# A change to a kernel

A Trainium2 kernel in raw Bass. Each change is traced through the code before it is run; then its result is given, and at the end why.

## The inputs

From the reference program:

~~~python
kernel_name = 'mk_recurrent_d1_jaxref_r8_bbd420'
_drawn_inputs = setup_inputs
def setup_inputs(seed: int=0):
    np.random.seed(seed)
    _w = jnp.asarray
    def _L0_attn_setup():
        import jax, jax.numpy as jnp
        import numpy as np
        B, S, E, H, Dh = (2, 256, 128, 16, 64)
        key = jax.random.key(seed)
        ks = jax.random.split(key, 8)
        w = 0.02
        return {'x': jax.random.normal(ks[0], (B, S, E), jnp.float32), 'Wq': jax.random.normal(ks[1], (H, Dh, E), jnp.float32) * w, 'bq': jax.random.normal(ks[2], (H, Dh), jnp.float32) * w, 'Wk': jax.random.normal(ks[3], (H, Dh, E), jnp.float32) * w, 'bk': jax.random.normal(ks[4], (H, Dh), jnp.float32) * w, 'Wv': jax.random.normal(ks[5], (H, Dh, E), jnp.float32) * w, 'bv': jax.random.normal(ks[6], (H, Dh), jnp.float32) * w, 'proj': jax.random.normal(ks[7], (H * Dh, E), jnp.float32) * w}
    _L0_attn_in = _L0_attn_setup()
    def _L0_ffn_setup():
        import jax, jax.numpy as jnp
        import numpy as np
        INT4_QMAX = 7.0
        def simulate_quantize_int4(w):
            scale = jnp.max(jnp.abs(w)) / INT4_QMAX
            q = jnp.clip(jnp.round(w / scale), -8.0, 7.0)
            return q * scale
        key = jax.random.key(seed)
        k_x, k_w, k_bias, k_a, k_b = jax.random.split(key, 5)
        d_in, features, rank = (128, 128, 16)
        x = jax.random.normal(k_x, (4, 1024, d_in), dtype=jnp.float32)
        kernel = jax.random.normal(k_w, (d_in, features), dtype=jnp.float32)
        bias = jax.random.normal(k_bias, (features,), dtype=jnp.float32)
        a = jax.random.normal(k_a, (d_in, rank), dtype=jnp.float32) * (1.0 / np.sqrt(d_in))
        b = jax.random.normal(k_b, (rank, features), dtype=jnp.float32) * 0.01
        return {'x': x, 'kernel': kernel, 'bias': bias, 'a': a, 'b': b}
    _L0_ffn_in = _L0_ffn_setup()
    _d = {'L0_attn_x': _L0_attn_in['x'], 'L0_attn_Wq': _L0_attn_in['Wq'], 'L0_attn_bq': _L0_attn_in['bq'], 'L0_attn_Wk': _L0_attn_in['Wk'], 'L0_attn_bk': _L0_attn_in['bk'], 'L0_attn_Wv': _L0_attn_in['Wv'], 'L0_attn_bv': _L0_attn_in['bv'], 'L0_attn_proj': _L0_attn_in['proj'], 'L0_ffn_kernel': _L0_ffn_in['kernel'], 'L0_ffn_bias': _L0_ffn_in['bias'], 'L0_ffn_a': _L0_ffn_in['a'], 'L0_ffn_b': _L0_ffn_in['b']}
    _x0 = _d['L0_attn_x']
    _d['L0_attn_x'] = jax.random.normal(jax.random.fold_in(jax.random.key(seed), 1), (4, 1024, 128), dtype=_x0.dtype)
    del _x0
    return _d
def setup_inputs(seed=0):
    import zlib
    import numpy as np
    out = dict(_drawn_inputs(seed))
    spreads = {}
    factors = {'L0_attn_Wq': 8.0,
     'L0_attn_bq': 8.0,
     'L0_attn_Wk': 8.0,
     'L0_attn_bk': 8.0,
     'L0_attn_Wv': 4.568,
     'L0_attn_bv': 4.16,
     'L0_attn_proj': 3.116,
     'L0_ffn_kernel': 3.774,
     'L0_ffn_bias': 8.0,
     'L0_ffn_a': 8.0,
     'L0_ffn_b': 8.0}
    for name, (base, spread) in spreads.items():
        noise = np.random.default_rng([zlib.crc32(name.encode()), seed]).standard_normal(out[name].shape)
        drawn = base * np.exp(spread * noise) if base else spread * noise
        out[name] = jnp.asarray(drawn.astype(out[name].dtype))
    for name, factor in factors.items():
        out[name] = (out[name] * factor).astype(out[name].dtype)
    return out
~~~

## The kernel

This version passes the check below. Parts that the changes do not touch are left out, as marked.

~~~python
import math
import concourse.bass as bass
from concourse import mybir
from contextlib import ExitStack
F32 = mybir.dt.float32
F32R = mybir.dt.float32r
F16 = mybir.dt.float16
BF16 = mybir.dt.bfloat16
ALU = mybir.AluOpType
ACT = mybir.ActivationFunctionType
AX = mybir.AxisListType
P = 128
B, S, E = 4, 1024, 128
H, D = 16, 64
HP = H // 2
T = S // P
HALF = 4 * P
R = 16
EPS = 1e-5
SCALE = float(D) ** 0.5
QMAX, QMIN = 7.0, -8.0
ROUND = 1.5 * 2.0 ** 23
LOW = -3.0e38
PIECES = [[(0, 0, 4)], [(1, 1, 3), (3, 3, 1)], [(2, 2, 2)],
          [(0, 4, 4)], [(1, 4, 4)], [(2, 4, 4)], [(3, 4, 4)], [(4, 4, 4)], [(5, 5, 3), (7, 7, 1)], [(6, 6, 2)]]
NPC = len(PIECES)
FIRST_OF, LAST_OF = {0: 0, 1: 3}, {0: 2, 1: 9}
MASKED = [k for k in range(NPC) if any(j == s for j, s, _ in PIECES[k])]
MAXES = [(i, 0, P * (i + 1), True) for i in range(4)]
for _i in range(4, T):
    MAXES += [(_i, 0, HALF, False), (_i, HALF, P * (_i - 3), True)]
NMX = len(MAXES)
SPLIT_LAG = 1
LAG = 4
SLOTS = 4
PART_SLOTS = 5
SPLIT_ON_DVE = ()
GAIN = 32.0
UNITS = B * HP
BODY = range(1, 1 + B)
LOOPS = (UNITS - 1) // B
REST = range(1 + B * LOOPS, UNITS)
QK_AT = (0, 2, 5, 7)
V_AT = {"v": (8, 10), "v2": (10, 12), "v3": (12, 14)}
MAX_AT = [8 + n * 15 // (2 * NMX) for n in range(2 * NMX)]
MAXT_AT = (16, 24)
W_AT = (11, 13)
GATE_AT, SILU_AT, GATET_AT = 12, (15, 16, 18), 19
ZT_AT = (18, 25)
PROJ_AT = 27
SLOTS_A_UNIT = 2 * NPC
def unit_items(u):
    items = []
    for k in range(SLOTS_A_UNIT):
        def due(slots, this, last):
            return [(this if slot < SLOTS_A_UNIT else last, n) for n, slot in enumerate(slots)
                    if slot % SLOTS_A_UNIT == k and 0 <= (this if slot < SLOTS_A_UNIT else last) < UNITS]
        maxes = due(MAX_AT, u + 1, u) if u else [x for x in due(MAX_AT, u + 1, u) if x[0]]
        items.append(("score", u, k))
        items += [("max", *x) for x in maxes[:1]]
        for kind, lag in (("split", SPLIT_LAG), ("pv", LAG)):
            items += [(kind, *x) for x in [(u, k - lag) if k >= lag else (u - 1, SLOTS_A_UNIT + k - lag)] if x[0] >= 0]
        items += [("maxT", *x) for x in due(MAXT_AT, u + 1, u)]
        items += [("zT", *x) for x in due(ZT_AT, u, u - 1)]
        items += [("proj", *x) for x in due((PROJ_AT,), u, u - 1)]
        if u == 0:
            items += FIRST_UNIT.get(k, [])
        items += [("gate", *x) for x in due((GATE_AT,), u, u)]
        items += [("silu", *x) for x in due(SILU_AT, u, u)]
        items += [("gateT", *x) for x in due((GATET_AT,), u, u)]
        items += [("qk", *x) for x in due(QK_AT, u + 1, u)]
        for kind, at in V_AT.items():
            items += [(kind, *x) for x in due(at, u + 1, u)]
        items += [("max", *x) for x in maxes[1:]]
        if u % B == 2 and u + 2 < UNITS:
            items += [("w", *x) for x in due(W_AT, u + 2, u)]
    return items
PRE = [("stats", 0, 0), ("w", 0, 0), ("w", 0, 1), ("norm", 0, 0), ("stats", 0, 1), ("xT", 0, 0), ("xT", 0, 1)]
PRE += [("qk", 0, n) for n in range(4)] + [("v", 0, 0), ("v", 0, 1), ("v2", 0, 0), ("v2", 0, 1), ("v3", 0, 0), ("v3", 0, 1)]
PRE += [("max", 0, n) for n in range(NMX)] + [("maxT", 0, 0)]
PRE += [("norm", 0, 1), ("xT", 0, 2), ("xT", 0, 3)] + [("max", 0, n) for n in range(NMX, 2 * NMX)]
FIRST_UNIT = {2: [("stats", 0, 2)], 3: [("norm", 0, 2)], 5: [("xT", 0, 4)], 7: [("xT", 0, 5)],
              8: [("stats", 0, 3), ("gk", 0, 0)], 9: [("norm", 0, 3), ("gk", 0, 1)], 10: [("gk", 0, 2), ("xT", 0, 6)],
              11: [("gk", 0, 3), ("xT", 0, 7)]}
TAIL = [("split", UNITS - 1, 2 * NPC - n) for n in range(SPLIT_LAG, 0, -1)]
TAIL += [("pv", UNITS - 1, 2 * NPC - n) for n in range(LAG, 0, -1)]
TAIL += [("zT", UNITS - 1, 1), ("proj", UNITS - 1, 0)]
TURN_KINDS = ("qk", "v", "maxT", "zT", "proj", "w", "gate", "gateT", "xT", "gk")
TURNS = [x for x in PRE + [y for u in range(UNITS) for y in unit_items(u)] + TAIL if x[0] in TURN_KINDS]
LOOP_TURN = TURNS.index(next(x for x in unit_items(1) if x[0] in TURN_KINDS))
PERIOD = sum(x[0] in TURN_KINDS for u in BODY for x in unit_items(u))
assert PERIOD % 2 == 0
PER_PAIR = ("w",)
def attention_kernel(nc, x, Wq, bq, Wk, bk, Wv, bv, proj, kern, bias, lora_a, lora_b, out):
# ... lines 95 to 99 left out
    with ctx:
        def sb(name, shape, dt=F32):
            return ctx.enter_context(nc.sbuf_tensor(name, shape, dt))
        x_sb = sb("x_sb", [P, B * T, E])
        xn = sb("xn", [P, B * T, E])
        gate_sb = sb("gate_sb", [P, E])
        out_sb = sb("out_sb", [P, 2, E])
        xT_hi = sb("xT_hi", [P, B * S], F32R)
        xT_lo = sb("xT_lo", [P, B * S], F32R)
# ... lines 109 to 117 left out
        QA = sb("QA", [P, 2, 2, S], F32R)
        KA = sb("KA", [P, 2, 2, S], F32R)
        QB = sb("QB", [D + 1, 2, 2, S], F32R)
        KB = sb("KB", [D + 1, 2, 2, S], F32R)
        V1 = sb("V1", [P, 2, T, 2, D + 1], BF16)
        V23 = sb("V23", [P, 2, 2, T, 2, D], BF16)
        v_sb = sb("v_sb", [P, 2, HALF])
        v_rest = sb("v_rest", [P, 2, HALF])
# ... lines 126 to 129 left out
        zT = sb("zT", [P, 8, 2, D])
        mx = sb("mx", [P, 2, 12])
        neg_max = sb("neg_max", [T, 2, P], F32R)
# ... lines 133 to 137 left out
        g_bias = sb("g_bias", [P, 1])[:, :]
        g_exp = sb("g_exp", [P, P])
        g_den = sb("g_den", [P, P])
        gT = sb("gT", [P, P])
        stats = sb("stats", [P, B * T, 6])
# ... lines 143 to 153 left out
        bank = [ctx.enter_context(nc.psum_tensor(f"bank{i}", [P, HALF], F32)) for i in range(8)]
        score_ps, max_ps, z_ps, turn_ps = bank[0:2], bank[2:4], bank[4:6], bank[6:8]
        count = {}
        def sem(name, per, span=1, weight=1, lead=0):
            count[name] = (ctx.enter_context(nc.semaphore(name)), per, span, weight, lead)
            return name
# ... lines 160 to 163 left out
        turn_ready = {k: sem(f"{k}_ready", n, span=B if k in PER_PAIR else 1) for k, n in turns.items()}
        probs_ready = sem("probs_ready", 2 * NPC)
        p_hi_ready = sem("p_hi_ready", 2 * NPC)
        v1_ready = sem("v1_ready", 2)
        v2_ready = sem("v2_ready", 2)
# ... lines 169 to 172 left out
        g_abs_ready = sem("g_abs_ready", 1)
# ... lines 174 to 176 left out
        v_stored = sem("v_stored", 2)
        v_rest_ready = sem("v_rest_ready", 2)
# ... lines 179 to 189 left out
        g_steps = sem("g_steps", 5)
# ... lines 191 to 197 left out
        out_written = [sem(f"out_written{par}", 1, span=2, weight=16, lead=1) for par in range(2)]
        def by_head(ap):
            return ap.rearrange("p (t h d) -> p t h d", t=4, h=2)
        def inc(ins, name):
            ins.then_inc(count[name][0], count[name][3])
        def wait(eng, name, hp, u, n):
            s, per, span, weight, lead = count[name]
            fixed = (u // span * per + n + lead) * weight
            if isinstance(hp, int):
                assert hp == 0
                if fixed > 0:
                    eng.wait_ge(s, fixed)
            else:
                assert fixed > 0, (name, u, n)
                eng.wait_ge(s, hp * (B // span * per * weight) + fixed)
        def freed(turn):
            kind, u, n = turn
            name = {"qk": lo_ready, "v": v_stored, "maxT": neg_max_ready, "zT": zT_copied, "proj": gated,
                    "w": w_lo_ready, "gate": g_steps, "gateT": gate_stored, "xT": xT_lo_ready, "gk": gk_used}[kind]
            return name, u, n + 1
        def turn_bank(turn):
            return turn_ps[(TURNS.index(turn) - LOOP_TURN) % 2]
        def run(eng, item):
            for x in PRE + unit_items(0):
                item(0, *x)
            with eng.Fori(0, LOOPS) as hp:
                for u in BODY:
                    for x in unit_items(u):
                        item(hp, *x)
            for u in REST:
                for x in unit_items(u):
                    item(0, *x)
            for x in TAIL:
                item(0, *x)
        s_x = [ctx.enter_context(nc.semaphore(f"x_loaded{b}")) for b in range(B)]
# ... lines 233 to 235 left out
        s = {n: ctx.enter_context(nc.semaphore(n)) for n in names}
        block = ctx.enter_context(nc.Block())
        @block.sync
        def _(sp):
# ... lines 240 to 243 left out
            for b in range(1, B):
                sp.dma_start(x_sb[:, b * T:(b + 1) * T, :], x_t[:, b * T:(b + 1) * T, :]).then_inc(s_x[b], 16)
            sp.dma_start(pj[:, :].rearrange("p (c e) -> p c e", e=E), proj.rearrange("(c p) e -> p c e", p=P)).then_inc(s["pj_loaded"], 16)
            def item(hp, kind, u, n):
                par = u % 2
                if (kind, n) == ("qk", 1):
                    wait(sp, hi_ready, hp, u, 4)
                    inc(sp.dma_start(QA[D:P, par, :, :].bitcast(F32), QA[0:D, par, :, :].bitcast(F32)), qA_filled)
                elif (kind, n) == ("qk", 3):
                    wait(sp, hi_ready, hp, u, 8)
                    inc(sp.dma_start(KB[0:D, par, :, :].bitcast(F32), KA[0:D, par, :, :].bitcast(F32)), kB_filled)
                elif kind == "maxT":
                    wait(sp, neg_max_ready, hp, u, n + 1)
                    inc(sp.dma_start(QB[D:D + 1, par, n, :].bitcast(F32), neg_max[:, n, :].bitcast(F32)), max_row[n])
                elif kind == "proj":
                    wait(sp, out_ready, hp, u, 1)
                    inc(sp.dma_start(out[u % B, bass.ds((hp + u // B) * P, P), :], out_sb[:, par, :]), out_written[par])
            for name in out_written:
                sp.sem_inc(count[name][0], 16)
            run(sp, item)
            for name in out_written:
                wait(sp, name, 0, UNITS, 0)
        @block.gpsimd
        def _(pool):
            def load_pair(pair):
                for i, w in enumerate(w_rows):
                    inc(pool.dma_start(w_nat[:, i, :], w[bass.ds(pair * P, P), :]), w_loaded)
            load_pair(0)
            pool.dma_start(kw, kern).then_inc(s["gw_loaded"], 16)
            pool.dma_start(la, lora_a).then_inc(s["gw_loaded"], 16)
            pool.dma_start(lb, lora_b).then_inc(s["gw_loaded"], 16)
            pool.dma_start(g_bias, bias.rearrange("(p a) -> p a", a=1)).then_inc(s["gw_loaded"], 16)
            pool.memset(minus_half, -0.5).then_inc(s["pow_ready"], 1)
            pool.memset(ident[:, :], 0.0).then_inc(s["ident_zero"], 1)
# ... lines 278 to 284 left out
            for par in range(2):
                pool.memset(V1[:, par, :, :, D:D + 1], SCALE).then_inc(s["fixed_ready"], 1)
            pool.wait_ge(s["pow_ready"], 1)
            def item(hp, kind, u, n):
                if kind == "w" and n == 1:
                    wait(pool, turn_ready["w"], hp, u, 2)
                    load_pair((hp + u // B + 1) % HP)
                elif kind == "split" and n not in SPLIT_ON_DVE:
# ... lines 293 to 300 left out
                elif kind == "score" and n % NPC in MASKED:
                    segments = PIECES[n % NPC]
                    slot = probs[:, n % SLOTS, :].rearrange("p (t n) -> p t n", n=P)
                    diag = slot[:, 0::3, :] if len(segments) == 2 else slot[:, 0:1, :]
                    wait(pool, probs_ready, hp, u, n + 1)
                    pool.sem_inc(s["probs_seen"], 1)
                    inc(pool.affine_select(out=diag, in_=diag, compare_op=ALU.is_ge, fill=0.0, base=0,
                                           pattern=[[0, len(segments)], [1, P]], channel_multiplier=-1), masked_ready)
            run(pool, item)
            wait(pool, w_loaded, 0, UNITS, 3)
        @block.scalar
        def _(act):
            act.wait_ge(s["consts_loaded"], 48)
            def item(hp, kind, u, n):
                turn, par = (kind, u, n), u % 2
                if kind == "score":
                    wait(act, scores_ready, hp, u, n + 1)
                    wait(act, p_lo_ready, hp, u, n + 1 - SLOTS)
                    cols = P * sum(w for _, _, w in PIECES[n % NPC])
                    inc(nc.scalar.activation(probs[:, n % SLOTS, 0:cols], score_ps[n % 2][:, 0:cols], ACT.Exp,
                                             scale=1.0 / SCALE), probs_ready)
                elif kind == "split":
                    if n % NPC in MASKED:
                        wait(act, masked_ready, hp, u, n // NPC * len(MASKED) + MASKED.index(n % NPC) + 1)
                    else:
                        wait(act, probs_ready, hp, u, n + 1)
                    wait(act, probs_used, hp, u, n + 1 - PART_SLOTS)
                    cols = P * sum(w for _, _, w in PIECES[n % NPC])
                    inc(nc.scalar.activation(p_hi[:, n % PART_SLOTS, 0:cols], probs[:, n % SLOTS, 0:cols], ACT.Copy),
                        p_hi_ready)
                elif kind in ("v2", "v3"):
                    part, src, name, made = {"v2": (V1[:, par, :, :, 0:D], v_sb, v_stored, v1_ready),
                                             "v3": (V23[:, 0, par, :, :, :], v_rest, v_rest_ready, v2_ready)}[kind]
                    wait(act, name, hp, u, n + 1)
                    inc(nc.scalar.activation(part[:, 4 * n:4 * n + 4], by_head(src[:, n, :]), ACT.Copy), made)
                elif kind == "qk":
                    which, half = n // 2, n % 2
                    wait(act, turn_ready[kind], hp, u, n + 1)
                    if u % B == 0 and n == 0:
                        wait(act, w_hi_ready, hp, u, 2)
                    for h in range(2):
                        dst = (QA, KA)[which][0:D, par, h, half * HALF:(half + 1) * HALF]
                        inc(nc.scalar.activation(dst, turn_bank(turn)[h * D:(h + 1) * D, :], ACT.Identity,
                                                 bias=b_act[:, which, h:h + 1]), hi_ready)
                elif kind == "zT":
                    wait(act, turn_ready[kind], hp, u, n + 1)
                    if n == 0:
                        wait(act, turn_ready["proj"], hp, u, 0)
                    for tp in range(2):
                        row = (2 * n + tp) * 16
                        src = turn_bank(turn)[:, tp * 2 * P:(tp + 1) * 2 * P].rearrange("p (h a c) -> p c h a", h=2, c=8)
                        ins = nc.scalar.copy(zT[:, :, :, row:row + 16], src)
                    inc(ins, zT_copied)
                elif kind == "w":
                    wait(act, turn_ready[kind], hp, u, n + 1)
                    cols = slice(0, 2 * P) if n == 0 else slice(2 * P, 3 * P)
                    if n == 0:
                        wait(act, hi_ready, hp, u, 0)
                        nc.scalar.copy(b_act[:, :, :], b_all[:, :, bass.ds((hp + u // B) * 2, 2)])
                    inc(nc.scalar.activation(wT_hi[:, cols], turn_bank(turn)[:, 0:cols.stop - cols.start], ACT.Copy),
                        w_hi_ready)
                elif kind == "xT":
                    wait(act, turn_ready[kind], hp, u, n + 1)
                    inc(nc.scalar.activation(xT_hi[:, n * HALF:(n + 1) * HALF], turn_bank(turn)[:, :], ACT.Copy),
                        xT_hi_ready)
                elif kind == "gate":
                    wait(act, turn_ready[kind], hp, u, 1)
                    if u == 0:
                        act.wait_ge(s["gw_loaded"], 64)
                    wait(act, gT_ready, hp, u, 0)
                    inc(nc.scalar.activation(g_exp[:, :], turn_bank(turn)[:, 0:P], ACT.Abs, bias=g_bias), g_abs_ready)
                    wait(act, g_abs_ready, hp, u, 1)
                    inc(nc.scalar.activation(g_exp[:, :], g_exp[:, :], ACT.Exp, scale=-1.0), g_exp_ready)
                elif kind == "gateT":
                    wait(act, turn_ready[kind], hp, u, 1)
                    wait(act, gated, hp, u, 0)
                    inc(nc.scalar.copy(gate_sb[:, :], turn_bank(turn)[:, 0:E]),
                        gate_stored)
            run(act, item)
        @block.vector
        def _(dve):
            dve.sem_inc(count[gated][0], 1)
            for par in range(2):
                nc.vector.memset(KB[D:D + 1, par, :, :].bitcast(F32), 1.0).then_inc(s["fixed_ready"], 1)
            dve.wait_ge(s["causal_ready"], 1)
            step = [0]
            def then(ins):
                step[0] += 1
                ins.then_inc(s["gw_step"], 1)
                dve.wait_ge(s["gw_step"], step[0])
            def gk_part(n, ps):
                if n == 0:
                    inc(nc.vector.reduce_max(kmax_row[0:1, 0:1], ps[0:1, 0:P], AX.X), gk_used)
                elif n == 1:
                    inc(nc.vector.tensor_copy(laT, ps[0:R, 0:P]), gk_used)
                elif n == 2:
                    inc(nc.vector.tensor_scalar(kmax[:, 1:2], ps[:, 0:1], 1.0 / QMAX, None, ALU.mult), gk_used)
                    wait(dve, gk_used, 0, 0, 3)
                    then(nc.vector.reciprocal(kmax[:, 2:3], kmax[:, 1:2]))
                    then(nc.vector.tensor_scalar(kw_q, kw, kmax[:, 2:3], None, ALU.mult))
                    then(nc.vector.tensor_scalar(kw_q, kw_q, ROUND, -ROUND, ALU.add, ALU.add))
                    then(nc.vector.tensor_scalar(kw_q, kw_q, QMIN, QMAX, ALU.max, ALU.min))
                else:
                    inc(nc.vector.scalar_tensor_tensor(out=kw_sum, in0=kw_q, scalar=kmax[:, 1:2], in1=ps[:, 0:P],
                                                       op0=ALU.mult, op1=ALU.add), gk_used)
                    wait(dve, gk_used, 0, 0, 4)
                    then(nc.vector.tensor_copy(gw_hi[:, :], kw_sum))
                    nc.vector.tensor_tensor(out=gw_lo[:, :], in0=kw_sum, in1=gw_hi[:, :].bitcast(F32), op=ALU.subtract
                                            ).then_inc(s["gw_ready"], 1)
            def row_max(hp, u, n):
                h, (i, _, keys, diagonal) = n // NMX, MAXES[n % NMX]
                col = i if diagonal else T + i - 4
                ps = max_ps[n % 2][:, 0:keys]
                if n % NMX == 0:
                    wait(dve, turn_ready["maxT"], hp, u, h + 1 - 2)
                wait(dve, maxes_ready, hp, u, n + 1)
                if diagonal:
                    dve.sem_inc(s["max_seen"], 1)
                    ins = nc.vector.tensor_tensor_reduce(out=ps, in0=ps, in1=causal[:, HALF - keys:HALF], scale=1.0,
                                                         scalar=LOW, op0=ALU.add, op1=ALU.max,
                                                         accum_out=mx[:, h, col:col + 1])
                else:
                    ins = nc.vector.reduce_max(mx[:, h, col:col + 1], ps, AX.X)
                inc(ins, maxes_used)
                if n % NMX == NMX - 1:
                    wait(dve, maxes_used, hp, u, n + 1)
                    inc(nc.vector.tensor_tensor(out=mx[:, h, 4:8], in0=mx[:, h, 4:8], in1=mx[:, h, 8:12], op=ALU.max),
                        mx_ready)
            def store_z(hp, u, h, half):
                ps = z_ps[half][:, 0:4 * (D + 1)].rearrange("p (t c) -> p t c", t=4)
                n = h * 2 + half + 1
                wait(dve, probs_used, hp, u, h * NPC + LAST_OF[half] + 1)
                inc(nc.vector.reciprocal(rden[:, half, :], ps[:, :, D]), rden_ready)
                if h == 0:
                    wait(dve, turn_ready["zT"], hp, u, half + 1 - 2)
                wait(dve, rden_ready, hp, u, n)
                for tp in range(2):
                    ins = nc.vector.tensor_tensor(
                        out=z[:, 2 * half + tp, h, :].rearrange("p (c d) -> p c d", c=2),
                        in0=ps[:, 2 * tp:2 * tp + 2, 0:D],
                        in1=rden[:, half, 2 * tp:2 * tp + 2].unsqueeze(2).to_broadcast([P, 2, D]), op=ALU.mult)
                inc(ins, z_stored)
            def item(hp, kind, u, n):
                turn, par = (kind, u, n), u % 2
                if kind == "stats":
                    dve.wait_ge(s_x[n], 16)
                    for t in range(n * T, (n + 1) * T):
                        nc.vector.bn_stats(stats[:, t, :], x_sb[:, t, :]).then_inc(s["stats_done"], 1)
                    for t in range(n * T, (n + 1) * T):
                        dve.wait_ge(s["stats_done"], t + 1)
                        nc.vector.bn_aggr(mv[:, t, :], stats[:, t, :]).then_inc(s["mv_done"], 1)
                    dve.wait_ge(s["mv_done"], (n + 1) * T)
                    nc.vector.tensor_scalar(mv[:, n * T:(n + 1) * T, 1], mv[:, n * T:(n + 1) * T, 1], EPS, None,
                                            ALU.add).then_inc(s["var_eps_done"], 1)
                    if n == B - 1:
                        dve.wait_ge(s["gw_loaded"], 64)
                        nc.vector.tensor_reduce(kmax[:, 0:1], kw, AX.X, ALU.max, apply_absolute_value=True
                                                ).then_inc(s["kmax_ready"], 1)
                elif kind == "norm":
                    dve.wait_ge(s["rstd_done"], n + 1)
                    for t in range(n * T, (n + 1) * T):
                        nc.vector.tensor_scalar(xn[:, t, :], x_sb[:, t, :], mv[:, t, 0:1], mv[:, t, 1:2],
                                                ALU.subtract, ALU.mult).then_inc(s["xn_done"], 1)
                elif kind == "xT":
                    cols = slice(n * HALF, (n + 1) * HALF)
                    wait(dve, xT_hi_ready, hp, u, n + 1)
                    inc(nc.vector.tensor_tensor(out=xT_lo[:, cols], in0=turn_bank(turn)[:, :],
                                                in1=xT_hi[:, cols].bitcast(F32), op=ALU.subtract), xT_lo_ready)
                elif kind == "gk":
                    wait(dve, turn_ready[kind], hp, u, n + 1)
                    gk_part(n, turn_bank(turn))
                elif kind == "pv" and n % NPC in (LAST_OF[0], LAST_OF[1]):
                    store_z(hp, u, n // NPC, int(n % NPC == LAST_OF[1]))
                elif kind == "max":
                    row_max(hp, u, n)
                elif kind == "qk":
                    which, half = n // 2, n % 2
                    cols = slice(half * HALF, (half + 1) * HALF)
                    wait(dve, hi_ready, hp, u, 2 * (n + 1))
                    if u % B == 0 and n == 0:
                        wait(dve, w_lo_ready, hp, u, 2)
                    for h in range(2):
                        hi = (QA, KA)[which][0:D, par, h, cols]
                        lo = (QB[0:D, par, h, cols], KA[D:P, par, h, cols])[which]
                        ins = nc.vector.scalar_tensor_tensor(out=lo, in0=turn_bank(turn)[h * D:(h + 1) * D, :],
                                                             scalar=b_dve[:, which, h:h + 1], in1=hi.bitcast(F32),
                                                             op0=ALU.add, op1=ALU.subtract)
                    inc(ins, lo_ready)
                elif kind == "v":
                    wait(dve, turn_ready[kind], hp, u, n + 1)
                    wait(dve, v1_ready, hp, u, n + 1 - 2)
                    inc(nc.vector.tensor_tensor(
                        out=v_sb[:, n, :].rearrange("p (t c) -> p t c", t=4),
                        in0=turn_bank(turn)[:, :].rearrange("p (t c) -> p t c", t=4),
                        in1=bv_cur[:, :].unsqueeze(1).to_broadcast([P, 4, P]), op=ALU.add), v_stored)
                elif kind == "v2":
                    wait(dve, v1_ready, hp, u, n + 1)
                    inc(nc.vector.tensor_tensor(out=by_head(v_rest[:, n, :]), in0=by_head(v_sb[:, n, :]),
                                                in1=V1[:, par, 4 * n:4 * n + 4, :, 0:D], op=ALU.subtract),
                        v_rest_ready)
                elif kind == "v3":
                    wait(dve, v2_ready, hp, u, n + 1)
                    inc(nc.vector.tensor_tensor(out=V23[:, 1, par, 4 * n:4 * n + 4, :, :],
                                                in0=by_head(v_rest[:, n, :]),
                                                in1=V23[:, 0, par, 4 * n:4 * n + 4, :, :], op=ALU.subtract), v3_ready)
                elif kind == "split" and n in SPLIT_ON_DVE:
                    cols = P * sum(w for _, _, w in PIECES[n % NPC])
                    wait(dve, p_hi_ready, hp, u, n + 1)
                    wait(dve, p_lo_ready, hp, u, n)
                    inc(nc.vector.tensor_tensor(out=p_lo[:, n % PART_SLOTS, 0:cols], in0=probs[:, n % SLOTS, 0:cols],
                                                in1=p_hi[:, n % PART_SLOTS, 0:cols], op=ALU.subtract), p_lo_ready)
                elif kind == "maxT":
                    wait(dve, turn_ready[kind], hp, u, n + 1)
                    wait(dve, max_row[n], hp, u, 0)
                    inc(nc.vector.tensor_scalar(neg_max[:, n, :], turn_bank(turn)[0:T, 0:P], -1.0, SCALE * math.log(GAIN),
                                                ALU.mult, ALU.add), neg_max_ready)
                elif kind == "proj":
                    wait(dve, turn_ready[kind], hp, u, 1)
                    wait(dve, gate_stored, hp, u, 1)
                    wait(dve, out_written[par], hp, u, 0)
                    inc(nc.vector.tensor_tensor(out=out_sb[:, par, :], in0=turn_bank(turn)[:, 0:E],
                                                in1=gate_sb[:, :], op=ALU.mult), gated)
                    wait(dve, gated, hp, u, 1)
                    inc(nc.vector.tensor_tensor(out=out_sb[:, par, :], in0=out_sb[:, par, :],
                                                in1=x_sb[:, bass.ds(u % B * T + hp + u // B, 1), :], op=ALU.add),
                        out_ready)
                elif kind == "w":
                    cols = slice(0, 2 * P) if n == 0 else slice(2 * P, 3 * P)
                    pair = hp + u // B
                    if n == 0:
                        wait(dve, v_stored, hp, u - 1, 2)
                        nc.vector.tensor_copy(b_dve[:, :, :], b_all[:, :, bass.ds(pair * 2, 2)])
                        nc.vector.tensor_copy(bv_cur[:, :], bv_all[:, bass.ds(pair * P, P)])
                    wait(dve, w_hi_ready, hp, u, n + 1)
                    inc(nc.vector.tensor_tensor(out=wT_lo[:, cols], in0=turn_bank(turn)[:, 0:cols.stop - cols.start],
                                                in1=wT_hi[:, cols].bitcast(F32), op=ALU.subtract), w_lo_ready)
                elif kind == "gate":
                    wait(dve, g_abs_ready, hp, u, 1)
                    wait(dve, turn_ready["gateT"], hp, u, 0)
                    inc(nc.vector.tensor_scalar(gT[:, :], turn_bank(turn)[:, 0:P], g_bias, None, ALU.add), g_steps)
                elif kind == "silu":
                    if n == 0:
                        wait(dve, g_exp_ready, hp, u, 1)
                        inc(nc.vector.tensor_scalar(g_den[:, :], g_exp[:, :], 1.0, None, ALU.add), g_steps)
                        wait(dve, g_steps, hp, u, 2)
                        inc(nc.vector.scalar_tensor_tensor(out=g_exp[:, :], in0=gT[:, :], scalar=0.0, in1=g_exp[:, :],
                                                           op0=ALU.is_ge, op1=ALU.max), g_steps)
                    elif n == 1:
                        inc(nc.vector.reciprocal(g_den[:, :], g_den[:, :]), g_steps)
                    else:
                        wait(dve, g_steps, hp, u, 4)
                        inc(nc.vector.tensor_tensor(out=gT[:, :], in0=gT[:, :], in1=g_exp[:, :], op=ALU.mult), g_steps)
                        wait(dve, g_steps, hp, u, 5)
                        inc(nc.vector.tensor_tensor(out=gT[:, :], in0=gT[:, :], in1=g_den[:, :], op=ALU.mult),
                            gT_ready)
            dve.wait_ge(s["consts_loaded"], 48)
            run(dve, item)
        @block.tensor
        def _(pe):
            mm = nc.tensor.matmul
            pe.wait_ge(s["ident_ready"], 1)
            def three(out, w_hi, w_lo, m_hi, m_lo, **kw):
                mm(out, w_hi, m_hi, start=True, stop=False, **kw)
                mm(out, w_hi, m_lo, start=False, stop=False, **kw)
                return mm(out, w_lo, m_hi, start=False, stop=True, **kw)
            def item(hp, kind, u, n):
                turn, b, par = (kind, u, n), u % B, u % 2
                if kind == "score":
                    h, k = n // NPC, n % NPC
# ... lines 570 to 616 left out
                elif kind == "max":
                    h, (i, key0, keys, _) = n // NMX, MAXES[n % NMX]
                    if n in (0, 4):
                        wait(pe, lo_ready, hp, u, 4 if n else 3)
                    if n == 0:
                        wait(pe, qA_filled, hp, u, 1)
# ... lines 623 to 625 left out
                elif kind in TURN_KINDS:
                    if TURNS.index(turn) >= 2:
                        name, before, at = freed(TURNS[TURNS.index(turn) - 2])
                        wait(pe, name, hp, before, at)
                    ps = turn_bank(turn)
                    if kind == "qk":
# ... lines 632 to 696 left out
_INS = ["L0_attn_x", "L0_attn_Wq", "L0_attn_bq", "L0_attn_Wk", "L0_attn_bk", "L0_attn_Wv", "L0_attn_bv",
        "L0_attn_proj", "L0_ffn_kernel", "L0_ffn_bias", "L0_ffn_a", "L0_ffn_b"]
def kernel(**inputs):
# ... lines 700 to 705 left out
    for name in _INS:
        a = _np.ascontiguousarray(inputs[name])
        arrays[f"in_{name}_dram"] = a
        args.append(nc.dram_tensor(f"in_{name}_dram", a.shape, _mybir.dt.from_np(a.dtype), kind="ExternalInput").ap())
    args.append(nc.dram_tensor("out_dram", (B, S, E), _mybir.dt.float32, kind="ExternalOutput").ap())
# ... lines 711 to 714 left out
~~~

## The check

Each version is built for the chip and then run in the instruction-level simulator with its race detector on. The run must end, and the outputs must be finite and agree with the reference within bounds. A version can fail by a data race, a semaphore race, a deadlock, NaN or inf, wrong values, a read of memory that it has not written, or a refusal by the build. The simulator fills memory that was never written with NaN and refuses most reads of bytes that still belong to an earlier tile.

## Change 1, to the kernel above

~~~diff
--- before.py
+++ after.py
@@ -40,51 +40,52 @@
 BODY = range(1, 1 + B)
 LOOPS = (UNITS - 1) // B
 REST = range(1 + B * LOOPS, UNITS)
-QK_AT = (0, 2, 5, 7)
-V_AT = {"v": (8, 10), "v2": (10, 12), "v3": (12, 14)}
+SLOTS_A_UNIT = 2 * NPC
+TIMES = [
+    ("maxT", (16, 24), 1), ("neg_max", (17, 25), 1),
+    ("zT", (18, 25), 0), ("zT_copy", (19, 26), 0),
+    ("proj", (27,), 0), ("out", (28,), 0),
+    ("gate", (12,), 0), ("g_exp", (13,), 0), ("g_y", (14,), 0),
+    ("silu", (17, 20, 21), 0), ("gateT", (22,), 0), ("gate_copy", (23,), 0),
+    ("z", (7, 14, 17, 24), 0),
+    ("qk", (0, 2, 5, 7), 1), ("qk_lo", (1, 3, 6, 8), 1),
+    ("v", (8, 10), 1), ("v_add", (9, 11), 1), ("v1", (10, 12), 1),
+    ("v_rest", (11, 13), 1), ("v2", (12, 14), 1), ("v3", (13, 15), 1),
+]
 MAX_AT = [8 + n * 15 // (2 * NMX) for n in range(2 * NMX)]
-MAXT_AT = (16, 24)
-W_AT = (11, 13)
-GATE_AT, SILU_AT, GATET_AT = 12, (15, 16, 18), 19
-ZT_AT = (18, 25)
-PROJ_AT = 27
-SLOTS_A_UNIT = 2 * NPC
+W_AT = (12, 14)
 def unit_items(u):
     items = []
+    def due(slots, ahead):
+        found = [(u + ahead - slot // SLOTS_A_UNIT, n) for n, slot in enumerate(slots) if slot % SLOTS_A_UNIT == k]
+        return [x for x in found if 0 <= x[0] < UNITS]
     for k in range(SLOTS_A_UNIT):
-        def due(slots, this, last):
-            return [(this if slot < SLOTS_A_UNIT else last, n) for n, slot in enumerate(slots)
-                    if slot % SLOTS_A_UNIT == k and 0 <= (this if slot < SLOTS_A_UNIT else last) < UNITS]
-        maxes = due(MAX_AT, u + 1, u) if u else [x for x in due(MAX_AT, u + 1, u) if x[0]]
+        maxes = [x for x in due(MAX_AT, 1) if x[0]]
         items.append(("score", u, k))
         items += [("max", *x) for x in maxes[:1]]
-        for kind, lag in (("split", SPLIT_LAG), ("pv", LAG)):
-            items += [(kind, *x) for x in [(u, k - lag) if k >= lag else (u - 1, SLOTS_A_UNIT + k - lag)] if x[0] >= 0]
-        items += [("maxT", *x) for x in due(MAXT_AT, u + 1, u)]
-        items += [("zT", *x) for x in due(ZT_AT, u, u - 1)]
-        items += [("proj", *x) for x in due((PROJ_AT,), u, u - 1)]
+        items += [("split", *x) for x in due([n + SPLIT_LAG for n in range(SLOTS_A_UNIT)], 0)]
+        items += [("pv", *x) for x in due([n + LAG for n in range(SLOTS_A_UNIT)], 0)]
+        for kind, slots, ahead in TIMES:
+            items += [(kind, *x) for x in due(slots, ahead)]
         if u == 0:
             items += FIRST_UNIT.get(k, [])
-        items += [("gate", *x) for x in due((GATE_AT,), u, u)]
-        items += [("silu", *x) for x in due(SILU_AT, u, u)]
-        items += [("gateT", *x) for x in due((GATET_AT,), u, u)]
-        items += [("qk", *x) for x in due(QK_AT, u + 1, u)]
-        for kind, at in V_AT.items():
-            items += [(kind, *x) for x in due(at, u + 1, u)]
         items += [("max", *x) for x in maxes[1:]]
-        if u % B == 2 and u + 2 < UNITS:
-            items += [("w", *x) for x in due(W_AT, u + 2, u)]
+        if u % B == 2 and u + 2 < UNITS and k in W_AT:
+            items.append(("w", u + 2, W_AT.index(k)))
     return items
 PRE = [("stats", 0, 0), ("w", 0, 0), ("w", 0, 1), ("norm", 0, 0), ("stats", 0, 1), ("xT", 0, 0), ("xT", 0, 1)]
-PRE += [("qk", 0, n) for n in range(4)] + [("v", 0, 0), ("v", 0, 1), ("v2", 0, 0), ("v2", 0, 1), ("v3", 0, 0), ("v3", 0, 1)]
-PRE += [("max", 0, n) for n in range(NMX)] + [("maxT", 0, 0)]
+for _n in range(4):
+    PRE += [("qk", 0, _n), ("qk_lo", 0, _n)]
+PRE += [(kind, 0, n) for kind in ("v", "v_add", "v1", "v_rest", "v2", "v3") for n in range(2)]
+PRE += [("max", 0, n) for n in range(NMX)] + [("maxT", 0, 0), ("neg_max", 0, 0)]
 PRE += [("norm", 0, 1), ("xT", 0, 2), ("xT", 0, 3)] + [("max", 0, n) for n in range(NMX, 2 * NMX)]
 FIRST_UNIT = {2: [("stats", 0, 2)], 3: [("norm", 0, 2)], 5: [("xT", 0, 4)], 7: [("xT", 0, 5)],
-              8: [("stats", 0, 3), ("gk", 0, 0)], 9: [("norm", 0, 3), ("gk", 0, 1)], 10: [("gk", 0, 2), ("xT", 0, 6)],
-              11: [("gk", 0, 3), ("xT", 0, 7)]}
+              8: [("stats", 0, 3), ("gk", 0, 0)], 9: [("norm", 0, 3), ("gk", 0, 1)], 10: [("gk", 0, 2)],
+              11: [("xT", 0, 6), ("gk", 0, 3)], 13: [("xT", 0, 7)]}
 TAIL = [("split", UNITS - 1, 2 * NPC - n) for n in range(SPLIT_LAG, 0, -1)]
 TAIL += [("pv", UNITS - 1, 2 * NPC - n) for n in range(LAG, 0, -1)]
-TAIL += [("zT", UNITS - 1, 1), ("proj", UNITS - 1, 0)]
+TAIL += [(kind, UNITS - 1, n) for kind, n in (("z", 3), ("silu", 1), ("silu", 2), ("gateT", 0), ("gate_copy", 0),
+                                              ("zT", 1), ("zT_copy", 1), ("proj", 0), ("out", 0))]
 TURN_KINDS = ("qk", "v", "maxT", "zT", "proj", "w", "gate", "gateT", "xT", "gk")
 TURNS = [x for x in PRE + [y for u in range(UNITS) for y in unit_items(u)] + TAIL if x[0] in TURN_KINDS]
 LOOP_TURN = TURNS.index(next(x for x in unit_items(1) if x[0] in TURN_KINDS))
@@ -252,10 +253,10 @@
                 elif (kind, n) == ("qk", 3):
                     wait(sp, hi_ready, hp, u, 8)
                     inc(sp.dma_start(KB[0:D, par, :, :].bitcast(F32), KA[0:D, par, :, :].bitcast(F32)), kB_filled)
-                elif kind == "maxT":
+                elif kind == "neg_max":
                     wait(sp, neg_max_ready, hp, u, n + 1)
                     inc(sp.dma_start(QB[D:D + 1, par, n, :].bitcast(F32), neg_max[:, n, :].bitcast(F32)), max_row[n])
-                elif kind == "proj":
+                elif kind == "out":
                     wait(sp, out_ready, hp, u, 1)
                     inc(sp.dma_start(out[u % B, bass.ds((hp + u // B) * P, P), :], out_sb[:, par, :]), out_written[par])
             for name in out_written:
@@ -328,9 +329,9 @@
                     cols = P * sum(w for _, _, w in PIECES[n % NPC])
                     inc(nc.scalar.activation(p_hi[:, n % PART_SLOTS, 0:cols], probs[:, n % SLOTS, 0:cols], ACT.Copy),
                         p_hi_ready)
-                elif kind in ("v2", "v3"):
-                    part, src, name, made = {"v2": (V1[:, par, :, :, 0:D], v_sb, v_stored, v1_ready),
-                                             "v3": (V23[:, 0, par, :, :, :], v_rest, v_rest_ready, v2_ready)}[kind]
+                elif kind in ("v1", "v2"):
+                    part, src, name, made = {"v1": (V1[:, par, :, :, 0:D], v_sb, v_stored, v1_ready),
+                                             "v2": (V23[:, 0, par, :, :, :], v_rest, v_rest_ready, v2_ready)}[kind]
                     wait(act, name, hp, u, n + 1)
                     inc(nc.scalar.activation(part[:, 4 * n:4 * n + 4], by_head(src[:, n, :]), ACT.Copy), made)
                 elif kind == "qk":
@@ -342,13 +343,13 @@
                         dst = (QA, KA)[which][0:D, par, h, half * HALF:(half + 1) * HALF]
                         inc(nc.scalar.activation(dst, turn_bank(turn)[h * D:(h + 1) * D, :], ACT.Identity,
                                                  bias=b_act[:, which, h:h + 1]), hi_ready)
-                elif kind == "zT":
-                    wait(act, turn_ready[kind], hp, u, n + 1)
+                elif kind == "zT_copy":
+                    wait(act, turn_ready["zT"], hp, u, n + 1)
                     if n == 0:
                         wait(act, turn_ready["proj"], hp, u, 0)
                     for tp in range(2):
                         row = (2 * n + tp) * 16
-                        src = turn_bank(turn)[:, tp * 2 * P:(tp + 1) * 2 * P].rearrange("p (h a c) -> p c h a", h=2, c=8)
+                        src = turn_bank(("zT", u, n))[:, tp * 2 * P:(tp + 1) * 2 * P].rearrange("p (h a c) -> p c h a", h=2, c=8)
                         ins = nc.scalar.copy(zT[:, :, :, row:row + 16], src)
                     inc(ins, zT_copied)
                 elif kind == "w":
@@ -363,18 +364,18 @@
                     wait(act, turn_ready[kind], hp, u, n + 1)
                     inc(nc.scalar.activation(xT_hi[:, n * HALF:(n + 1) * HALF], turn_bank(turn)[:, :], ACT.Copy),
                         xT_hi_ready)
-                elif kind == "gate":
-                    wait(act, turn_ready[kind], hp, u, 1)
+                elif kind == "g_exp":
+                    wait(act, turn_ready["gate"], hp, u, 1)
                     if u == 0:
                         act.wait_ge(s["gw_loaded"], 64)
                     wait(act, gT_ready, hp, u, 0)
-                    inc(nc.scalar.activation(g_exp[:, :], turn_bank(turn)[:, 0:P], ACT.Abs, bias=g_bias), g_abs_ready)
+                    inc(nc.scalar.activation(g_exp[:, :], turn_bank(("gate", u, 0))[:, 0:P], ACT.Abs, bias=g_bias), g_abs_ready)
                     wait(act, g_abs_ready, hp, u, 1)
                     inc(nc.scalar.activation(g_exp[:, :], g_exp[:, :], ACT.Exp, scale=-1.0), g_exp_ready)
-                elif kind == "gateT":
-                    wait(act, turn_ready[kind], hp, u, 1)
+                elif kind == "gate_copy":
+                    wait(act, turn_ready["gateT"], hp, u, 1)
                     wait(act, gated, hp, u, 0)
-                    inc(nc.scalar.copy(gate_sb[:, :], turn_bank(turn)[:, 0:E]),
+                    inc(nc.scalar.copy(gate_sb[:, :], turn_bank(("gateT", u, 0))[:, 0:E]),
                         gate_stored)
             run(act, item)
         @block.vector
@@ -469,11 +470,11 @@
                 elif kind == "gk":
                     wait(dve, turn_ready[kind], hp, u, n + 1)
                     gk_part(n, turn_bank(turn))
-                elif kind == "pv" and n % NPC in (LAST_OF[0], LAST_OF[1]):
-                    store_z(hp, u, n // NPC, int(n % NPC == LAST_OF[1]))
+                elif kind == "z":
+                    store_z(hp, u, n // 2, n % 2)
                 elif kind == "max":
                     row_max(hp, u, n)
-                elif kind == "qk":
+                elif kind == "qk_lo":
                     which, half = n // 2, n % 2
                     cols = slice(half * HALF, (half + 1) * HALF)
                     wait(dve, hi_ready, hp, u, 2 * (n + 1))
@@ -482,18 +483,18 @@
                     for h in range(2):
                         hi = (QA, KA)[which][0:D, par, h, cols]
                         lo = (QB[0:D, par, h, cols], KA[D:P, par, h, cols])[which]
-                        ins = nc.vector.scalar_tensor_tensor(out=lo, in0=turn_bank(turn)[h * D:(h + 1) * D, :],
+                        ins = nc.vector.scalar_tensor_tensor(out=lo, in0=turn_bank(("qk", u, n))[h * D:(h + 1) * D, :],
                                                              scalar=b_dve[:, which, h:h + 1], in1=hi.bitcast(F32),
                                                              op0=ALU.add, op1=ALU.subtract)
                     inc(ins, lo_ready)
-                elif kind == "v":
-                    wait(dve, turn_ready[kind], hp, u, n + 1)
+                elif kind == "v_add":
+                    wait(dve, turn_ready["v"], hp, u, n + 1)
                     wait(dve, v1_ready, hp, u, n + 1 - 2)
                     inc(nc.vector.tensor_tensor(
                         out=v_sb[:, n, :].rearrange("p (t c) -> p t c", t=4),
-                        in0=turn_bank(turn)[:, :].rearrange("p (t c) -> p t c", t=4),
+                        in0=turn_bank(("v", u, n))[:, :].rearrange("p (t c) -> p t c", t=4),
                         in1=bv_cur[:, :].unsqueeze(1).to_broadcast([P, 4, P]), op=ALU.add), v_stored)
-                elif kind == "v2":
+                elif kind == "v_rest":
                     wait(dve, v1_ready, hp, u, n + 1)
                     inc(nc.vector.tensor_tensor(out=by_head(v_rest[:, n, :]), in0=by_head(v_sb[:, n, :]),
                                                 in1=V1[:, par, 4 * n:4 * n + 4, :, 0:D], op=ALU.subtract),
@@ -509,16 +510,16 @@
                     wait(dve, p_lo_ready, hp, u, n)
                     inc(nc.vector.tensor_tensor(out=p_lo[:, n % PART_SLOTS, 0:cols], in0=probs[:, n % SLOTS, 0:cols],
                                                 in1=p_hi[:, n % PART_SLOTS, 0:cols], op=ALU.subtract), p_lo_ready)
-                elif kind == "maxT":
-                    wait(dve, turn_ready[kind], hp, u, n + 1)
+                elif kind == "neg_max":
+                    wait(dve, turn_ready["maxT"], hp, u, n + 1)
                     wait(dve, max_row[n], hp, u, 0)
-                    inc(nc.vector.tensor_scalar(neg_max[:, n, :], turn_bank(turn)[0:T, 0:P], -1.0, SCALE * math.log(GAIN),
+                    inc(nc.vector.tensor_scalar(neg_max[:, n, :], turn_bank(("maxT", u, n))[0:T, 0:P], -1.0, SCALE * math.log(GAIN),
                                                 ALU.mult, ALU.add), neg_max_ready)
-                elif kind == "proj":
-                    wait(dve, turn_ready[kind], hp, u, 1)
+                elif kind == "out":
+                    wait(dve, turn_ready["proj"], hp, u, 1)
                     wait(dve, gate_stored, hp, u, 1)
                     wait(dve, out_written[par], hp, u, 0)
-                    inc(nc.vector.tensor_tensor(out=out_sb[:, par, :], in0=turn_bank(turn)[:, 0:E],
+                    inc(nc.vector.tensor_tensor(out=out_sb[:, par, :], in0=turn_bank(("proj", u, 0))[:, 0:E],
                                                 in1=gate_sb[:, :], op=ALU.mult), gated)
                     wait(dve, gated, hp, u, 1)
                     inc(nc.vector.tensor_tensor(out=out_sb[:, par, :], in0=out_sb[:, par, :],
@@ -534,10 +535,10 @@
                     wait(dve, w_hi_ready, hp, u, n + 1)
                     inc(nc.vector.tensor_tensor(out=wT_lo[:, cols], in0=turn_bank(turn)[:, 0:cols.stop - cols.start],
                                                 in1=wT_hi[:, cols].bitcast(F32), op=ALU.subtract), w_lo_ready)
-                elif kind == "gate":
+                elif kind == "g_y":
                     wait(dve, g_abs_ready, hp, u, 1)
                     wait(dve, turn_ready["gateT"], hp, u, 0)
-                    inc(nc.vector.tensor_scalar(gT[:, :], turn_bank(turn)[:, 0:P], g_bias, None, ALU.add), g_steps)
+                    inc(nc.vector.tensor_scalar(gT[:, :], turn_bank(("gate", u, 0))[:, 0:P], g_bias, None, ALU.add), g_steps)
                 elif kind == "silu":
                     if n == 0:
                         wait(dve, g_exp_ready, hp, u, 1)
~~~

### Trace

1. The diff in order.
 - A table `TIMES` replaces `QK_AT`, `V_AT`, `GATE_AT` and the others. `silu` moves from (15,16,18) to (17,20,21), `gateT` from 19 to 22, and `W_AT` from (11,13) to (12,14).
 - `due(slots, ahead)` gives unit `u + ahead - slot // 20`.
 - `PRE`, `FIRST_UNIT` and `TAIL` are rebuilt; xT 6 and 7 move later.
 - SP: the handlers become `neg_max` and `out`.
 - ACT: they become `v1`/`v2`, `zT_copy`, `g_exp` and `gate_copy`, reading banks through `turn_bank(("zT", u, n))` and the like.
 - DVE: they become `z`, `qk_lo`, `v_add`, `v_rest`, `neg_max`, `out` and `g_y`.
 - No buffer, semaphore or operand shape changes.

2. Names. Does each handler still run for its old work? DVE's old "v2" is `v_rest`, and its "v3" stays. ACT's old "v2"/"v3" are `v1`/`v2`, writing `V1` and `V23[:, 0, ...]`. PE takes its work from `TURN_KINDS`, whose members keep their names. `z` n=0..3 gives (h, half) = (0,0), (0,1), (1,0), (1,1), matching the old pv n = 2, 9, 12, 19. Nothing is handled twice or dropped.

3. Bank parity. Turns per unit: qk 4, v 2, maxT 2, zT 2, proj, gate, gateT = 13. Four units plus two w turns make 54, which is even, so `assert PERIOD % 2 == 0` holds. UNITS is 32, LOOPS 7, REST 29..31. Each body entry is preceded by maxT(next,0), then zT(u,0), in unit 0 as in unit 4, so the relative predecessors agree across trips.

4. Can a PE turn wait for a release that comes later in the common order? Each turn waits for turn i-2. Steady state by slot: qk0 at 0; gateT(u-1), qk1 at 2; maxT1 at 4; zT1(u-1), qk2 at 5; proj(u-1), qk3 at 7; v0 at 8; v1 at 10; gate and w0 at 12; w1 at 14; maxT0 at 16; zT0 at 18.
 - qk0 needs maxT0 (released at 17); gateT needs zT0 (19); qk1 needs qk0 (1); maxT1 needs gateT (3); zT1 needs qk1 (3).
 - qk2 needs maxT1, released by `neg_max` in the same slot 5, which `TIMES` lists before qk.
 - proj needs zT1 (6), qk3 needs qk2 (6). v0 needs proj, released by `out` in slot 8, listed before v.
 - v1 needs qk3 (8), gate needs v0 (9), w0 needs v1 (11). w1 needs gate, released by `g_y` at 14, listed ahead of w.
 - maxT0 and zT0 need turns released by 14.
 No cycle here.

5. Unit 0 with the extra turns: qk0, qk1, maxT1, qk2, xT4, qk3, xT5, v0, gk0, gk1, v1, gk2, xT6, gk3, gate, xT7, maxT0, zT0. The tight ones: xT4 needs maxT1 (`neg_max`, slot 5, earlier); v0 needs qk3 (`qk_lo` at 8, before v); gk1 needs v0 (`v_add` at 9, before FIRST_UNIT); xT6 needs v1 (`v_add` at 11, before it). gate needs xT6, xT7 needs gk3, maxT0 needs gate (14). xT6/7 serve batch 3, first projected for unit 3 during unit 2. norm 3 at 9 precedes them.

6. Last unit and tail. Unit 31 has no ahead work for 32. Its turns are gateT(30), maxT(31,1), zT(30,1), proj(30), gate, zT(31,0), then tail gateT, zT1, proj. Tail gateT needs gate; zT1 needs zT(31,0), copied at 19; proj needs gateT, and `gate_copy` precedes it. Slots of 20 or more left for unit 31 are split 19, pv 16..19, z 3, silu 1 and 2, gateT, gate_copy, zT 1, zT_copy 1, proj, out. `TAIL` has exactly these, with z 3 before zT 1.

7. Items of unit 0 that newly fall inside the hardware loop: does `assert fixed > 0` fire? silu 2 waits at 4 and 5; gate_copy waits `turn_ready["gateT"]` at 1. `wait(act, gated, hp, u, 0)` for u=0 gives fixed equal to `lead`. The declaration of `gated` is left out. However `dve.sem_inc(count[gated][0], 1)` starts the count at 1; with lead 0, `wait(dve, gated, hp, u, 1)` would never cover the product just issued before the in-place add, so the passing version implies lead 1. Fixed is then 1. `out_written` has lead=1, giving 16 for unit 0.

8. Gate buffers over the longer chain. `g_y(u)` at 14 overwrites gT after `turn_ready["gateT"]` for u-1, issued in unit u slot 2. `g_exp(u)` at 13 waits `gT_ready` of u-1, raised by silu 2 in unit u slot 1. silu 1 updates g_den after silu 0 waited g_steps 2, which covers the g_den write. silu 2 waits 4 and 5. `gate_copy(u)` at 23 waits the product of u-1, issued at slot 8 of unit u; `out(u)` at 28 waits `gate_stored`. Abs and `g_y` share a bank but `g_abs_ready` separates them, so the collision named in the Trainium skill's PSUM page does not arise.

9. z one slot later. z runs at 7, 14, 17, 24. pv first rewrites half 0 at 14 and 24, and half 1 at 17 and 27. z0=7, z1=14, z2=17, z3=24 are each earlier. zT0 at 18 and zT1 at 25 follow z2 and z3. PE's own waits for pv and zT are left out but their names and counts do not change. z's waits on `turn_ready["zT"]` concern zT of u-1, at latest slot 5 of u.

10. Weights. DVE w0 waits `v_stored, u - 1, 2`, the second `v_add` at 11; with W at the old 11 this would depend on the order within the slot, but it is now at 12. ACT w0's hi_ready for the prior unit is done at 7. wT is overwritten after PE's w turn, and matmuls complete in program order per the TensorE page, so the v matmuls at 8 and 10 have finished reading.

11. V chain and maxima. v_add 9/11, v1 10/12, v_rest 11/13, v2 12/14, v3 13/15 are each after their source; `v1_ready` at n-1 guards `v_sb` against ACT's `v1` read. First PE use is pv 0 in the next unit, slot 4. max n=0 at slot 8 needs lo_ready 3, from `qk_lo` 2 at slot 6; it comes before `qk_lo` 3 but does not need it. max 4 at slot 10 needs 4, done at 8. max 11 at 14 precedes maxT0; max 23 at 22 precedes maxT1 at 24. Unit 0 maxima are in PRE only, filtered by `if x[0]`.

12. SP order: in unit u it issues qk1, neg_max(u,1), qk3, out(u-1), neg_max(u+1,0). Each waits only for earlier items, and out behind qk3 waits for DVE at slot 8. No circular wait.

13. Every printed wait follows its increment in the common order and every reuse remains guarded. The riskiest new access is `gate_copy` of unit 0 inside the loop, overwriting `gate_sb`; `wait(act, gated, hp, u, 0)` closes it, with the initial increment. A pass is the forecast, with residual risk in the omitted PE lines.

Verdict before the run: it passes the check (chance of passing: 91 in 100).

### Result

The version passed the check.

## Why change 1 passed

A near version deadlocked:

~~~text
DeadlockException: Deadlock detected!
simulate(): machine quiescent with 7 timeline(s) still parked — deadlock:
  Core 0: ACT waits for PE, PE waits for DVE, DVE waits for ACT.
  The program has branches, so an instruction said to be still to come may never run.
  Core 0: ACT is stuck at I-1166 (Activation, kernel.py:365): xT_ready (Sem111) is 7 and must be >= 8. PE I-4879 (Matmult, kernel.py:682) would add 1, but comes 4 instructions after I-4875, where PE is stuck.
[cut]
~~~

From that version to this one:

~~~diff
--- before.py
+++ after.py
@@ -66,8 +66,8 @@
         items += [("split", *x) for x in due([n + SPLIT_LAG for n in range(SLOTS_A_UNIT)], 0)]
         items += [("pv", *x) for x in due([n + LAG for n in range(SLOTS_A_UNIT)], 0)]
+        for kind, slots, ahead in TIMES:
+            items += [(kind, *x) for x in due(slots, ahead)]
         if u == 0:
             items += FIRST_UNIT.get(k, [])
-        for kind, slots, ahead in TIMES:
-            items += [(kind, *x) for x in due(slots, ahead)]
         items += [("max", *x) for x in maxes[1:]]
         if u % B == 2 and u + 2 < UNITS and k in W_AT:
@@ -81,6 +81,6 @@
 PRE += [("norm", 0, 1), ("xT", 0, 2), ("xT", 0, 3)] + [("max", 0, n) for n in range(NMX, 2 * NMX)]
 FIRST_UNIT = {2: [("stats", 0, 2)], 3: [("norm", 0, 2)], 5: [("xT", 0, 4)], 7: [("xT", 0, 5)],
-              8: [("stats", 0, 3), ("gk", 0, 0)], 9: [("norm", 0, 3), ("gk", 0, 1)], 10: [("gk", 0, 2), ("xT", 0, 6)],
-              11: [("gk", 0, 3), ("xT", 0, 7)]}
+              8: [("stats", 0, 3), ("gk", 0, 0)], 9: [("norm", 0, 3), ("gk", 0, 1)], 10: [("gk", 0, 2)],
+              11: [("xT", 0, 6), ("gk", 0, 3)], 13: [("xT", 0, 7)]}
 TAIL = [("split", UNITS - 1, 2 * NPC - n) for n in range(SPLIT_LAG, 0, -1)]
 TAIL += [("pv", UNITS - 1, 2 * NPC - n) for n in range(LAG, 0, -1)]
~~~

The fragile place is unit 0, where extra `xT` and `gk` turns enter a two-bank rotation. PE waits for `freed(TURNS[TURNS.index(turn) - 2])`, so that release must not sit behind the waiting turn's own DVE item. This rule comes from the code.

Here slot 10 gives v1, gk2 and slot 11 gives xT6, gk3. xT6 waits for turn v1, which is released by `v_add` 1. `v_add` is due in slot 11 and now precedes `FIRST_UNIT`. xT7 in slot 13 waits for gk3, handled in slot 11.

The near version emitted `FIRST_UNIT` before `TIMES`. Its turns ran gk2, xT6, v1, gk3, xT7, so xT7 waited for v1. On DVE, `v_add` 1 came after xT7. DVE waited for `xT_hi_ready` from ACT, ACT for xT7 from PE, and PE for `v_stored` from DVE. The message shows ACT with `xT_ready` at 7 needing 8, and the same three-engine ring. PE's blocked wait at I-4875 is likely this one, since the message does not name its semaphore.

By count, both hunks are needed (not run). With only the reorder, xT6 in slot 10 waits for v1, whose `v_add` is in slot 11. With only the later xT turns, gk3 waits for v1 and precedes `v_add` 1 on DVE.

On a chip. No chip run of this version is shown, and a pass in the simulator leaves that open.

The trace in hindsight. The forecast was right. Step 5 decided it: it lists the unit 0 turns and closes "xT6 needs v1 (`v_add` at 11, before it)"; in the near version's order it was xT7 that needed v1, and that turned into a ring. The recount gives the same sequence and partners. Step 7 inferred the lead of `gated`, whose declaration is left out, from the printed `sem_inc` and from the earlier version's pass. Steps 9 and 11 place PE's `pv` work although its body is left out. Step 13 names `gate_copy` as the riskiest access, while the near run shows the unit 0 turn order was the tighter place. The pass settles, for the simulator, the doubts about `gated` and the omitted PE lines.

To carry over. When a consumer is split from its turn and moved to a later slot in a two-bank rotation, list the turns of the irregular first unit. Check that the release of turn i-2 precedes turn i's own consumer on that in-order engine, including the order within one slot.
